# A change to a kernel

A Trainium2 kernel in Tile. Each change is traced through the code before it is run; then its result is given, and at the end why.

## The inputs

From the reference program:

~~~python
kernel_name = 'mk_perceiver_d1_seqx_r4_887c45'
~~~

The reference program's inputs, by name, type and shape:

~~~text
x: float32 [16, 64, 1024]
ctx_1024: float32 [16, 1601, 256]
mask_SxS2_ff0: float32 [64, 1601]
L0_attn_w_gate: float32 [2752, 1024]
L0_attn_w_up: float32 [2752, 1024]
L0_attn_w_down: float32 [1024, 2752]
L0_ffn_router_w: float32 [8, 1024]
L0_ffn_router_b: float32 [8]
L0_ffn_A: float32 [8, 16, 1024]
L0_ffn_Bm: float32 [8, 1024, 16]
~~~

## The kernel

This version passes the check below. Parts that the changes do not touch are left out, as marked.

~~~python
import math
from contextlib import ExitStack
import concourse.bass as bass
import concourse.tile as tile
from concourse import mybir
from concourse.masks import make_identity
from concourse._compat import with_exitstack
F32 = mybir.dt.float32
I32 = mybir.dt.int32
BF16 = mybir.dt.bfloat16
I16 = mybir.dt.int16
U8 = mybir.dt.uint8
I8 = mybir.dt.int8
AF = mybir.ActivationFunctionType
ALU = mybir.AluOpType
AX = mybir.AxisListType
PSUM = bass.MemoryType.PSUM
P = 128
B, S, D = 16, 64, 1024
T, C = 1601, 256
HD = 32
NT = B * S // P
NTC = (T + P - 1) // P
TL = T - (NTC - 1) * P
PARTS = [(0, 289), (289, 801), (801, 1089), (1089, T)]
NCH = len(PARTS)
I = 2752
IC = 344
NIC = I // IC
NH = D // P
NIB = (I + P - 1) // P
NCC = NIC // 2
NB = NIB // 2
PARTS_D = [(0, 3), (3, 6), (6, 9), (9, NB)]
HC = D // 2
WC = 3 * HC
GW, DW = NCC * (NH // 2) * IC, NB * HC
NU = 16
assert I % 2 == 0
K_ZERO = I // 2
E, R = 8, 16
SCALING = 8.0 / R
EPS = 1e-5
LOWEST = -3.0e38
@with_exitstack
def tile_perceiver_layer(
# ... lines 47 to 59 left out
):
    nc = tc.nc
    const = ctx.enter_context(tc.tile_pool(name="const", bufs=1))
    dram = ctx.enter_context(
        tc.tile_pool(name="dram", bufs=1, space=bass.MemoryType.DRAM)
    )
    small = ctx.enter_context(tc.tile_pool(name="small", bufs=4))
    ident = const.tile([P, P], F32, name="ident")
    make_identity(nc, ident)
    neg_half = const.tile([P, 1], F32, name="neg_half")
    nc.gpsimd.memset(neg_half, -0.5)
    x = {}
    class InOrder:
        def __init__(self, engine):
            self.engine = engine
        def __getattr__(self, op):
            def emit(*args, **kwargs):
                return tc.keep_in_program_order(getattr(self.engine, op)(*args, **kwargs))
            return emit
    pe, dve, act = InOrder(nc.tensor), InOrder(nc.vector), InOrder(nc.scalar)
    pool, sp_queue = InOrder(nc.gpsimd), InOrder(nc.sync)
    class Norm:
        def __init__(self, xt, name):
            self.xt, self.name = xt, name
            self.st = small.tile([P, 2, 6], F32, tag="st", name=f"st_{name}")
        def half(self, j):
            dve.bn_stats(self.st[:, j, :], self.xt[:, j * 512 : (j + 1) * 512])
        def end(self):
            name = self.name
            mv = small.tile([P, 2], F32, tag="mv", name=f"mv_{name}")
            dve.bn_aggr(mv, self.st)
            ve = small.tile([P, 1], F32, tag="ve", name=f"ve_{name}")
            dve.tensor_scalar(ve, mv[:, 1:2], EPS, None, ALU.add)
            rstd = small.tile([P, 1], F32, tag="rstd", name=f"rstd_{name}")
            pool.tensor_tensor(rstd, ve, neg_half, ALU.pow)
            self.mean, self.rstd = mv[:, 0:1], rstd
    early, late = ExitStack(), ExitStack()
    def new_pool(stack, name, bufs, side="left", space=bass.MemoryType.SB):
        return stack.enter_context(
            tc.tile_pool(name=name, bufs=bufs, side=side, space=space, reuse_waits="tile")
        )
    ps_o = new_pool(ctx, "ps_o", 1, "left", PSUM)
    ffn = ctx.enter_context(ExitStack())
    a1 = new_pool(early, "a1", 1)
    ktp = new_pool(early, "kT", 3)
    qtp = new_pool(early, "qT", 2)
    scp = new_pool(early, "sc", 2)
    xnp = new_pool(late, "xn", 1, "right")
    vp = new_pool(late, "v", 3, "right")
    ptp = new_pool(late, "pT", 8, "right")
    otp = new_pool(late, "oT", 2, "right")
    twp = new_pool(early, "tw", 3)
    xp = new_pool(late, "x", 3, "right")
    ps_s = new_pool(early, "ps_s", 1, "left", PSUM)
    ps_t = new_pool(early, "ps_t", 4, "right", PSUM)
    xs = [dram.tile([P, D], F32, tag=f"xs{i}", name=f"xs{i}") for i in range(NT)]
    ts = [
        dram.tile([4, P, w.shape[2]], F32, tag=f"ts{k}", name=f"ts{k}")
        for k, w in enumerate((wg, wu, wd))
    ]
    sums = {}
    def sum_columns(u):
        w, t = (wg, wu, wd)[u // NU], ts[u // NU]
        n = w.shape[2] // NU
        cols = slice(u % NU * n, (u % NU + 1) * n)
        return [q.rearrange("j p f -> p j f")[:, :, cols] for q in (w, t)], n
    def sums_in(u):
        (w, _), n = sum_columns(u)
        sums[u] = twp.tile([P, 4, DW // NU], F32, tag="tw", name=f"tw{u}")[:, :, :n]
        pool.dma_start(sums[u], w)
    def sums_made(u):
        b11, b12, b21, b22 = (sums[u][:, j, :] for j in range(4))
        pool.tensor_tensor(b12, b12, b11, ALU.subtract)
        pool.tensor_tensor(b22, b22, b12, ALU.subtract)
        pool.tensor_tensor(b11, b22, b11, ALU.subtract)
        pool.tensor_tensor(b21, b21, b22, ALU.subtract)
    def sums_out(u):
        (_, t), _ = sum_columns(u)
        pool.dma_start(t, sums[u])
    def load_x(i, parts=1):
        x[i] = xp.tile([P, D], F32, tag="x", name=f"x{i}")
        for j in range(parts):
            cols = slice(j * D // parts, (j + 1) * D // parts)
            sp_queue.dma_start(x[i][:, cols], x_in[i * P : (i + 1) * P, cols])
    mask2 = a1.tile([P, T], F32, name="mask2")
    qT, kv, oT, rs_tok = {}, {}, {}, {}
    def load_kv(b):
        kT = [ktp.tile([P, T], F32, tag="kT", name=f"kT{b}_{h}") for h in range(2)]
        v = [vp.tile([P, NTC, P], F32, tag="v", name=f"v{b}_{h}") for h in range(2)]
        full = (NTC - 1) * P
        for h in range(2):
            rows = ctx_t[b, h * P : (h + 1) * P]
            if b == h == 0:
                for t0, t1 in PARTS:
                    cols = slice(t0, t1)
                    sp_queue.dma_start(kT[h][:, cols], rows[:, cols])
                    for half in range(2):
                        sp_queue.dma_start(
                            mask2[half * S : (half + 1) * S, cols], mask[:, cols]
                        )
            else:
                sp_queue.dma_start(kT[h], rows)
        for h in range(2):
            cols = ctx_v[b, :, h * P : (h + 1) * P]
            sp_queue.dma_start(
                v[h][:, : NTC - 1, :], cols[:full].rearrange("(c p) d -> p c d", p=P)
            )
            sp_queue.dma_start(v[h][:TL, NTC - 1, :], cols[full:])
        kv[b] = kT, v
    def scaled_rows(i, norm, engine):
        xn = xnp.tile([P, 2, 4, 4, HD], F32, tag="xn", name=f"xn{i}")
        xv = x[i].rearrange("p (h g r d) -> p h r g d", h=2, g=4, r=4)
        for h in range(2):
            engine.tensor_scalar(
                xn[:, h], xv[:, h], norm.mean, norm.rstd, ALU.subtract, ALU.mult
            )
        return xn
    def turn_queries(i, xn, h):
        if h == 0:
            qT[i] = qtp.tile([P, 2, 2, 4, S], F32, tag="qt", name=f"qt{i}")
        pt = ps_t.tile([P, 4, P], F32, tag="pt", name=f"ptq{i}_{h}")
        for r in range(4):
            pe.transpose(pt[:, r, :], xn[:, h, r].rearrange("p g d -> p (g d)"), ident)
        act.activation(
            qT[i][:, h].rearrange("p b r s -> p r b s"),
            pt.rearrange("p r (b s) -> p r b s", b=2),
            AF.Copy, scale=1.0 / math.sqrt(HD),
        )
    class Group:
        def __init__(self, b, h, rh):
            self.b, self.h, self.rh = b, h, rh
            self.name = f"{b}_{h}_{rh}"
            self.sc, self.pT = {}, {}
        def scores(self, c, spare=False):
            b, h, rh = self.b, self.h, self.rh
            if c == 0:
                self.sc = [
                    scp.tile([P, T], F32, tag=f"sc{g}", name=f"sc{g}_{self.name}")
                    for g in range(4)
                ]
                self.mx = small.tile([P, 4, NCH], F32, tag="mx", name=f"mx_{self.name}")
                self.sums = small.tile([P, 4], F32, tag="sums", name=f"sums_{self.name}")
                if (h, rh) == (0, 1) and b + 1 < B:
                    load_kv(b + 1)
            t0, t1 = PARTS[c]
            homes = [[(ps_s, f"ps{g}"), (ps_t, "pt")] for g in range(3)]
            homes.append([(ps_t, "pt"), (ps_o, "po")])
            self.ps = []
            for g in range(4):
                home, tag = homes[g][spare]
                ps = home.tile([P, 512], F32, tag=tag, name=f"ps{g}_{self.name}_{c}")
                self.ps.append(ps)
            for g in range(4):
                rows = slice(g * HD, (g + 1) * HD)
                q = qT[b // 2][rows, h, b % 2, 2 * rh : 2 * rh + 2, :]
                pe.matmul(
                    self.ps[g][:, : t1 - t0],
                    q.rearrange("p r s -> p (r s)"),
                    kv[b][0][h][rows, t0:t1],
                    start=True,
                    stop=True,
                )
        def masked(self, c, heads=range(4)):
            t0, t1 = PARTS[c]
            for g in heads:
                dve.tensor_tensor_reduce(
                    out=self.sc[g][:, t0:t1],
                    in0=self.ps[g][:, : t1 - t0],
                    in1=mask2[:, t0:t1],
                    scale=1.0,
                    scalar=LOWEST,
                    op0=ALU.add,
                    op1=ALU.max,
                    accum_out=self.mx[:, g, c : c + 1],
                )
            if c == NCH - 1 and 2 in heads:
                self.nm = small.tile([P, 4], F32, tag="nm", name=f"nm_{self.name}")
                dve.tensor_reduce(self.nm, self.mx, AX.X, ALU.max, negate=True)
        def softmax(self, g):
            act.activation(
                self.sc[g], self.sc[g], AF.Exp, bias=self.nm[:, g : g + 1], scale=1.0,
                accum_out=self.sums[:, g : g + 1],
            )
        def turn(self, heads):
            copies, rest = [], None
            for g in heads:
                self.pT[g] = ptp.tile([P, NTC, P], F32, tag="pT", name=f"pT{g}_{self.name}")
            parts = [(g, q, q + 4) for g in heads for q in range(0, NTC - 1, 4)]
            for g, c0, c1 in parts + [(g, NTC - 1, NTC) for g in heads]:
                w = min(P, T - c0 * P)
                if w < P and rest:
                    pt = rest
                else:
                    pt = ps_t.tile([P, 4, P], F32, tag="pt", name=f"pt{g}_{self.name}_{c0}")
                k = 0
                if w < P:
                    k, rest = heads.index(g), pt
                for c in range(c0, c1):
                    pe.transpose(
                        pt[:w, k + c - c0, :], self.sc[g][:, c * P : c * P + w], ident
                    )
                copies.append(
                    (self.pT[g][:w, c0:c1, :], pt[:w, k : k + c1 - c0, :])
                )
            return copies
        def values(self, c0, c1):
            if c0 == 0:
                self.po = ps_o.tile([P, 512], F32, tag="po", name=f"po_{self.name}")
                self.po = self.po[:, :P]
            po, v = self.po, kv[self.b][1][self.h]
            for c in range(c0, c1):
                w = min(P, T - c * P)
                for g in range(4):
                    pe.matmul(
                        po[g * HD : (g + 1) * HD, :],
                        v[:w, c, g * HD : (g + 1) * HD],
                        self.pT[g][:w, c, :],
                        start=(c == 0),
                        stop=(c == NTC - 1),
                    )
        def keep(self):
            i, bb = self.b // 2, self.b % 2
            if bb == 0 and self.h == 0 and self.rh == 0:
                oT[i] = otp.tile([P, 2, 4, 2, S], F32, tag="oT", name=f"oT{i}")
                rs_tok[i] = small.tile([P, 2, 4, 4], F32, tag="rs", name=f"rs{i}")
            act.copy(
                oT[i][:, self.h, 2 * self.rh : 2 * self.rh + 2, bb, :],
                self.po.rearrange("p (r s) -> p r s", r=2),
            )
            for rl in range(2):
                dve.reciprocal(
                    rs_tok[i][bb * S : (bb + 1) * S, self.h, 2 * self.rh + rl, :],
                    self.sums[rl * S : (rl + 1) * S, :],
                )
    att = {}
    def finish_tile(i, h, home=ps_t, tag="pt"):
        if h == 0:
            att[i] = xnp.tile([P, 2, 4, 4, HD], F32, tag="xn", name=f"att{i}")
        rows = att[i][:, h]
        pt = home.tile([P, 4, P], F32, tag=tag, name=f"pto{i}_{h}")
        for r in range(4):
            pe.transpose(
                pt[:, r, :], oT[i][:, h, r].rearrange("p b s -> p (b s)"), ident
            )
        def add():
            pool.tensor_tensor(
                rows, rows, rs_tok[i][:, h].unsqueeze(3).to_broadcast([P, 4, 4, HD]),
                ALU.mult,
            )
            xv = x[i].rearrange("p (h g r d) -> p h r g d", h=2, g=4, r=4)
            pool.tensor_tensor(xv[:, h], xv[:, h], rows, ALU.add)
        return (rows, pt.rearrange("p r (g d) -> p r g d", g=4)), add
    load_x(0, 2)
    load_kv(0)
    groups = [Group(b, h, rh) for b in range(B) for h in range(2) for rh in range(2)]
    ng = len(groups)
    norm = Norm(x[0], "q0")
    for j in range(2):
        norm.half(j)
    norm.end()
    xn = scaled_rows(0, norm, dve)
    warm = ps_t.tile([P, 4, P], F32, tag="pt", name="warm")
    for _ in range(24):
        pe.transpose(warm[:, 0, :], ident, ident)
    for h in range(2):
        turn_queries(0, xn, h)
    for group, c in [(groups[0], c) for c in range(NCH)] + [(groups[1], c) for c in range(2)]:
        group.scores(c, spare=c % 2 == 1)
        if c % 2 == 0:
            for _ in range(4):
                pe.transpose(group.ps[3][:, 3 * P :], ident, ident)
        group.masked(c)
    for g in range(2):
        groups[0].softmax(g)
    first, first_xn = (xnp, otp), {}
    for n in range(ng):
        i, m = n // 8 + 1, n % 8
        group = groups[n]
        last = n == ng - 1
        if m == 2 and i < NT:
            load_x(i)
        if m == 4 and n > 8:
            sp_queue.dma_start(xs[i - 2], x[i - 2])
        if n == ng - 3:
            for j in range(2):
                x[j] = xp.tile([P, D], F32, tag="x", name=f"x{j}_f")
                sp_queue.dma_start(x[j], xs[j])
        for d in range(2):
            add = None
            long = (groups[n + 1], 2 * d + 1) if n + 1 < ng and n + d > 0 else None
            short = (groups[n + 1 + d], 2 - 2 * d) if n + 1 + d < ng else None
            if long:
                long[0].scores(long[1])
            if i < NT and d == 1 and m >= 6:
                turn_queries(i, xn, m - 6)
            if n > 8 and 3 <= 2 * m + d <= 4:
                copy, add = finish_tile(i - 2, 1 - d)
                act.copy(*copy)
            copies = group.turn((2 * d, 2 * d + 1))
            on_act = 3 if last else 5
            for copy in copies[:on_act]:
                act.copy(*copy)
            if long:
                long[0].masked(long[1], (3, 0, 1, 2))
            for copy in copies[on_act:]:
                dve.tensor_copy(*copy)
            if short:
                short[0].scores(short[1])
                short[0].masked(short[1])
            if d == 0:
                for g in (2, 3):
                    group.softmax(g)
            elif n + 1 < ng:
                for g in range(2):
                    groups[n + 1].softmax(g)
            if add:
                add()
            if n > 0:
                groups[n - 1].values(*((0, NTC // 2), (NTC // 2, NTC))[d])
                if d == 1:
                    groups[n - 1].keep()
            if i < NT:
                if (m, d) == (4, 0):
                    norm = Norm(x[i], f"q{i}")
                if (m, d) in ((4, 0), (5, 0)):
                    norm.half(m - 4)
                if (m, d) == (5, 1):
                    norm.end()
                    xn = scaled_rows(i, norm, pool)
            if d == 1 and 0 <= n - 3 < 3 * NU:
                sums_made(n - 3)
                sums_out(n - 3)
            if d == 1 and 0 <= n - 2 < 3 * NU:
                sums_in(n - 2)
            if last:
                xn = first[d].tile([P, D], F32, tag=("xn", "oT")[d], name=f"xn_f{d}")
                norm = Norm(x[d], f"f{d}")
                norm.half(0)
                norm.half(1)
                norm.end()
                dve.tensor_scalar(xn, x[d], norm.mean, norm.rstd, ALU.subtract, ALU.mult)
                first_xn[d] = xn
    early.close()
    ring = new_pool(ffn, "ring", 6)
    hsp = new_pool(ffn, "hS", 2)
    sp = {0: new_pool(ffn, "s0", 2)}
    ps_g = new_pool(ffn, "ps_g", 5, "left", PSUM)
    ps_x = new_pool(ffn, "ps_x", 2, "right", PSUM)
    tmu, tmv = new_pool(ffn, "tmu", 2), new_pool(ffn, "tmv", 3)
    selp = mp = rp = sump = xdp = ra_sb = bm_sb = rb_sb = ra_sums = lower = marks = None
    def attention_over():
        nonlocal selp, mp, rp, sump, xdp, ra_sb, bm_sb, rb_sb, ra_sums, lower, marks
        late.close()
        sp[1] = new_pool(ffn, "s1", 4)
        sump = new_pool(ffn, "S1", 1)
        xdp = new_pool(ffn, "xd", 1)
        selp = new_pool(ffn, "sel", 1)
        mw = new_pool(ffn, "moe_w", 1)
        mp = new_pool(ffn, "moe", 1)
        rp = new_pool(ffn, "route", 2)
        marks = ps_o.tile([P, 512], F32, tag="po", name="marks").bitcast(I32)
        ra_sb = mw.tile([P, NH, E + E * R], F32, name="ra_sb")
        nc.scalar.dma_start(ra_sb, ra)
        bm_sb = mw.tile([E * R, D], F32, name="bm_sb")
        nc.scalar.dma_start(bm_sb, bm)
        rb_sb = mw.tile([P, E], F32, name="rb_sb")
        nc.scalar.dma_start(rb_sb, router_b.to_broadcast([P, E]))
        ra_sums = mw.tile([P, E + E * R], F32, name="ra_sums")
        lower = mw.tile([P, E, E], F32, name="lower")
# ... lines 429 to 431 left out
    def px_tile(shape, name):
        return ps_x.tile(shape, F32, tag="px", name=name)
# ... lines 434 to 438 left out
    PRODUCTS = {
# ... lines 440 to 442 left out
    ORDER = [6, 1, 2, 5, 7, 3, 4]
    def weight_part(k, quarter, c0, c1, name):
        w = ring.tile([P, WC], F32, tag="w", name=name)[:, : c1 - c0]
        summed, q = quarter
        home = ts[k] if summed else (wg, wu, wd)[k]
        nc.sync.dma_start(w, home[q, :, c0:c1])
        return w
    def quad_turned(src, dst, rank, name, after, takes=None):
        box, px = {}, plan.hold("px")
        def turn():
            pt = px_tile([P, 4, P], f"pt_{name}")
            for j in range(4):
                pe.transpose(pt[:, j, :], src()[:, j * P : (j + 1) * P], ident)
            box["pt"] = pt
        def copy():
            act.copy(dst(), box["pt"])
        t = add("PE", 0.55, turn, after, rank, takes=(px, takes))
        return add("ACT", 0.55, copy, [t], 0, frees=px)
    def measured(rows, junk, rank, name, after, margin=0.0, on_dve=0):
        box = {}
        def one(tag):
            box[tag] = small.tile([P, 1], F32, tag=tag, name=f"{tag}_{name}")
            return box[tag]
        def stats(j, last):
            if not last:
                box["st"] = small.tile([P, 2, 6], F32, tag="st", name=f"st_{name}")
            dve.bn_stats(box["st"][:, j, :], rows()[:, j * 512 : (j + 1) * 512])
            if last:
                mv = small.tile([P, 2], F32, tag="mv", name=f"mv_{name}")
                dve.bn_aggr(mv, box["st"])
                dve.tensor_scalar(one("ve"), mv[:, 1:2], EPS, None, ALU.add)
                dve.tensor_scalar(one("minus"), mv[:, 0:1], -1.0, None, ALU.mult)
        def mean():
            act.activation(
                junk(), rows(), AF.Copy, scale=-1.0 / D, accum_out=one("minus")
            )
        def squares():
            act.activation(
                junk(), rows(), AF.Square, bias=box["minus"], scale=1.0,
                accum_out=one("sq"),
            )
        def power():
            if not on_dve:
                pool.tensor_scalar(one("ve"), box["sq"], 1.0 / D, EPS, ALU.mult, ALU.add)
            pool.tensor_tensor(one("rstd"), box["ve"], neg_half, ALU.pow)
        if on_dve:
            j = on_dve - 1
            t = add("DVE", 0.7, lambda: stats(j, False), after[j : j + 1], rank)
            t = add("DVE", 1.25, lambda: stats(1 - j, True), after + [t], rank)
            return box, add("POOL", 0.6, power, [t], rank)
        t = add("ACT", 1.25, mean, after, rank, margin=margin)
        t = add("ACT", 1.25, squares, [t], rank)
        return box, add("POOL", 0.9, power, [t], rank)
    def normed(rows, xn, rank, name, after, margin=0.0):
        box, t = measured(rows, xn, rank, name, after, margin)
        def shift():
            box["shift"] = small.tile([P, 1], F32, tag="shift", name=f"shift_{name}")
            pool.tensor_tensor(box["shift"], box["minus"], box["rstd"], ALU.mult)
        def scale():
            act.activation(xn(), rows(), AF.Identity, bias=box["shift"], scale=box["rstd"])
        t = add("POOL", 0.3, shift, [t], rank)
        return add("ACT", 1.1, scale, [t], rank)
    def widen(k, n, pair, rank, name, first, gated):
        i1, i2 = pair
        done = {i: [None] * NIC for i in pair}
        for c in range(NCC):
            box = {}
            banks = {p: plan.hold("pg") for p in ORDER}
            held_u, opening = plan.hold("u"), plan.hold("opening")
            def unit(p, c=c, box=box):
                factor, quarter = PRODUCTS[p]
                w = weight_part(
                    k, quarter, c * 4 * IC, (c + 1) * 4 * IC, f"w_{name}_{c}_{p}"
                )
                pg = ps_g.tile([P, HC], F32, tag="pg", name=f"pg_{name}_{c}_{p}")
                box[p] = pg[:, :IC]
                for j in range(NH // 2):
                    pe.matmul(
                        box[p], hS[n][:, factor, j, :], w[:, j * IC : (j + 1) * IC],
                        start=(j == 0), stop=(j == NH // 2 - 1),
                    )
            def home(i, half, c=c):
                return s[i][:, (half * NCC + c) * IC : (half * NCC + c + 1) * IC]
            def summed(dst, q0, q1, box=box, c=c, home=home):
                if dst == "u":
                    box[dst] = tmu.tile([P, HC], F32, tag="u", name=f"u_{name}_{c}")[:, :IC]
                elif dst not in box and not gated:
                    box[dst] = home(*dst)
                elif dst not in box:
                    box[dst] = tmv.tile([P, IC], F32, tag="v", name=f"v_{name}_{c}_{dst}")
                if q1:
                    dve.tensor_tensor(box[dst], box[q0], box[q1], ALU.add)
                else:
                    act.copy(box[dst], box[q0])
            def end(dst, box=box, home=home):
                rows = home(*dst)
                if gated:
                    pool.tensor_tensor(rows, rows, box[dst], ALU.mult)
                else:
                    act.activation(rows, rows, AF.Silu)
            def sum_task(args, deps, frees=(), takes=None, engine="DVE", f=summed):
                return add(
                    engine, 0.44, lambda: f(*args), deps, 0, takes=takes, frees=frees
                )
            def ended(dst, dep, frees=None, c=c, f=end):
                i, half = dst
                done[i][half * NCC + c] = add(
                    "POOL" if gated else "ACT", 0.9 if gated else 0.44, lambda: f(dst),
                    [dep] + (gated or []), 0, frees=frees,
                )
            t = {}
            for j, p in enumerate(ORDER):
                t[p] = add(
                    "PE", 2.32, lambda p=p, f=unit: f(p),
                    first(p) + ([t[ORDER[j - 1]]] if j else []), rank,
                    takes=(banks[p], None if j else opening),
                    frees=(
                        opening if p == 7 else None,
                        held_h[n] if (k, c, p) == (1, NCC - 1, 4) else None,
                    ),
                )
            c11, c12, c21, c22 = (i1, 0), (i1, 1), (i2, 0), (i2, 1)
            held = {q: plan.hold("v") if gated else None for q in (c11, c12, c21, c22)}
            t["p1"] = sum_task((c11, 1, None), [t[1]], banks[1], held[c11], "ACT")
            t["u"] = sum_task(("u", 6, c11), [t["p1"], t[6]], banks[6], held_u)
            t["11"] = sum_task((c11, 2, c11), [t["u"], t[2]], banks[2])
# ... lines 569 to 580 left out
    def gate(pair, n, rank, after):
        i1, i2 = pair
        engine, name, cost = (dve, "DVE", 0.62) if n == 0 else (pool, "POOL", 1.25)
        turned, ahead = [], 5 if n else rank
        held_h[n] = plan.hold("hS")
        def quarters(q):
            if n not in hS:
                hS[n] = hsp.tile([P, 7, NH // 2, P], F32, tag="hS", name=f"hS{n}")
            return hS[n][:, q]
        for i in pair:
            def start(i=i):
                s[i] = sp[i % 6 > 1].tile([P, NIB * P], F32, tag="s", name=f"s{i}")
                pool.memset(s[i][:, I:], 0.0)
                if i not in first_xn:
                    nc.sync.dma_start(s[i][:, D : 2 * D], xs[i])
            t = add("POOL", 0.1, start, after(i), rank)
            if i not in first_xn:
                t = normed(
                    lambda i=i: s[i][:, D : 2 * D], lambda i=i: s[i][:, :D], ahead,
                    f"f{i}", [t], 15.0,
                )
            for half, q in enumerate((A11, A12) if i == i1 else (A21, A22)):
                turned.append(
                    quad_turned(
                        lambda i=i, half=half: first_xn.get(i, s[i])[
                            :, half * HC : (half + 1) * HC
                        ],
                        lambda q=q: quarters(q), ahead, f"f{i}_{half}", [t] + turned[:1],
                        None if turned else held_h[n],
                    )
                )
        def summed(dst, q0, q1, op):
            return lambda: engine.tensor_tensor(
                *(hS[n][:, q].rearrange("p k t -> p (k t)") for q in (dst, q0, q1)), op
            )
        hs[n] = turned
        t11, t12, t21, t22 = turned
        t1 = add(name, cost, summed(S1, A21, A22, ALU.add), [t21, t22], ahead)
        t2 = add(name, cost, summed(S2, S1, A11, ALU.subtract), [t1, t11], ahead)
        t3 = add(name, cost, summed(S3, A11, A21, ALU.subtract), [t1, t11], ahead)
        t4 = add(name, cost, summed(S4, A12, S2, ALU.subtract), [t2, t12], ahead)
        ready = {1: t11, 2: t12, 3: t4, 4: t22, 5: t1, 6: t2, 7: t3}
        return widen(0, n, pair, rank, f"g{n}", lambda p: [ready[p]] + (p == 6) * [t1, t3], None)
    def drop_small(pair, n, gated, after, up):
        box = {}
        def magnitudes():
            for j, i in enumerate(pair):
                a[j] = selp.tile([P, I], F32, tag=f"a{j}", name=f"a{i}")
                rank = selp.tile([P, I], I16, tag=f"rank{j}", name=f"rank{n}_{j}")
                box[f"rank{j}"], box[f"keep{j}"] = rank, rank.bitcast(BF16)
                dve.tensor_scalar(
                    a[j].bitcast(I32), s[i][:, :I].bitcast(I32), 0x7FFFFFFF, None,
                    ALU.bitwise_and,
                )
            box["junk0"] = selp.tile([P, I], U8, tag="junk0", name=f"junk{n}")
            for j in range(2):
                box[f"sign{j}"] = selp.tile([P, I], I8, tag=f"sign{j}", name=f"sign{n}_{j}")
            cand = small.tile([P, 2], I32, tag="cand", name=f"cand{n}")
            dve.memset(cand, 1 << 30)
            box["cand"] = cand
            box["over"] = small.tile([P, 2], F32, tag="over", name=f"over{n}")
        t = add("DVE", 3.4, magnitudes, gated[pair[0]] + gated[pair[1]] + after, 1)
        upped = up([t])
        for bit in range(30, -1, -1):
            def below():
                dve.tensor_scalar(
                    box["junk0"], a[0], box["cand"][:, 0:1].bitcast(F32),
                    float(-K_ZERO), ALU.is_lt, ALU.add,
                    accum_out=box["over"][:, 0:1],
                )
            def signs():
                act.activation(
                    box["sign1"], a[1], AF.Sign, bias=box["cand"][:, 1:2].bitcast(F32),
                    scale=-1.0, accum_out=box["over"][:, 1:2],
                )
            def settle(bit=bit):
                gone = marks[:, 2 * bit : 2 * bit + 2]
                dve.tensor_scalar(
                    gone, box["over"], 0.0, float(1 << bit), ALU.is_ge, ALU.mult
                )
                cand = small.tile([P, 2], I32, tag="cand", name=f"cand{n}_{bit}")
                dve.scalar_tensor_tensor(
                    cand, box["cand"], (1 << bit) >> 1, gone,
                    ALU.bitwise_or, ALU.bitwise_xor,
                )
                box["cand"] = cand
                box["over"] = small.tile([P, 2], F32, tag="over", name=f"over{n}_{bit}")
            t0 = add("DVE", 3.15, below, [t], 3)
            t1 = add("ACT", 2.8, signs, [t], 3)
            t = add("DVE", 0.35, settle, [t0, t1], 1)
        def sign_sums(j, what):
            box[what] = small.tile([P, 1], F32, tag=what, name=f"{what}{n}")
            act.activation(
                box[f"sign{j}"], a[j], AF.Sign, bias=box["cand"][:, j : j + 1].bitcast(F32),
                scale=-1.0, accum_out=box[what],
            )
        def square_sums():
            box["unequal"] = small.tile([P, 1], F32, tag="unequal", name=f"unequal{n}")
            act.activation(
                box["sign1"], box["sign1"], AF.Square, accum_out=box["unequal"]
            )
        def one_short():
            thr1 = box["cand"][:, 1:2]
            step = small.tile([P, 1], I32, tag="step", name=f"step{n}")
            dve.tensor_scalar(
                step, box["unequal"], box["trial"], float(2 * (I - K_ZERO)),
                ALU.subtract, ALU.is_gt,
            )
            dve.tensor_tensor(thr1, thr1, step, ALU.add)
# ... lines 690 to 697 left out
        for j, i in enumerate(pair):
            def ranks(h, j=j):
                cols = slice(h * I // 2, (h + 1) * I // 2)
                thr = box["cand"][:, j : j + 1].bitcast(F32)
                equal = box["junk0"][:, cols]
                dve.tensor_scalar(equal, a[j][:, cols], thr, None, ALU.is_equal)
                dve.tensor_tensor_scan(
                    box[f"rank{j}"][:, cols], equal, equal, 0.0, ALU.add, ALU.max
                )
            def limits(j=j):
                rank = box[f"rank{j}"]
                ties = small.tile([P, 2], F32, tag="ties", name=f"ties{n}_{j}")
                last = [rank[:, (h + 1) * I // 2 - 1 : (h + 1) * I // 2] for h in range(2)]
                some = small.tile([P, 1], F32, tag="some", name=f"some{n}_{j}")
                dve.tensor_scalar(some, last[0], box[f"bal{j}"], None, ALU.subtract)
                dve.tensor_scalar(
                    ties[:, 0:1], last[1], some, 0.5, ALU.add, ALU.mult
                )
                dve.tensor_tensor(ties[:, 1:2], ties[:, 0:1], last[0], ALU.subtract)
                box[f"ties{j}"] = ties
            def keep(h, j=j):
                cols = slice(h * I // 2, (h + 1) * I // 2)
                dve.scalar_tensor_tensor(
                    box[f"keep{j}"][:, cols], box[f"rank{j}"][:, cols],
                    box[f"ties{j}"][:, h : h + 1], box[f"sign{j}"][:, cols],
                    ALU.is_gt, ALU.is_gt,
                )
# ... lines 725 to 728 left out
            for h in range(2):
                t = add("DVE", 1.75, lambda h=h, f=keep: f(h), [t], 2)
            kept[i] = []
            for c in range(NCC):
                def zero(c=c, i=i, j=j):
                    rows, keep = (
                        q[:, :I].rearrange("p (h c) -> p h c", h=2)[
                            :, :, c * IC : (c + 1) * IC
                        ]
                        for q in (s[i], box[f"keep{j}"])
                    )
                    pool.tensor_tensor(rows, rows, keep, ALU.mult)
                deps = [t, upped[i][c], upped[i][NCC + c]]
                kept[i].append(add("POOL", 2.4, zero, deps, 0))
# ... lines 743 to 745 left out
    def turned(pair, rank, upped):
        done = {i: [] for i in pair}
        for q in range(0, NIB, 4):
            n = min(4, NIB - q)
            chunks = range(q * P // IC, min(NIC - 1, ((q + n) * P - 1) // IC) + 1)
            for i in pair:
                box, px = {}, plan.hold("px")
                def turn(q=q, n=n, i=i, box=box):
                    pt = px_tile([P, 4, P], f"ptd_{i}_{q}")
                    for c in range(q, q + n):
                        pe.transpose(
                            pt[:, c - q, :], s[i][:, c * P : (c + 1) * P], ident
                        )
                    box["pt"] = pt
                def copy(q=q, n=n, i=i, box=box):
                    act.copy(
                        s[i][:, q * P : (q + n) * P],
                        box["pt"][:, :n, :].rearrange("p c t -> p (c t)"),
                    )
                t = add(
# ... lines 766 to 769 left out
    def down(pair, n, rank, turns):
# ... lines 771 to 774 left out
        held_u, opening = plan.hold("u"), plan.hold("opening")
        def rows(quarter, j):
            b0, b1 = PARTS_D[j]
            if quarter == S1:
                return box["S1"][:, b0 * P : b1 * P]
            i, half = {
                A11: (i1, 0), S2: (i1, 0), A12: (i1, 1), S4: (i1, 1), S3: (i2, 0),
                A22: (i2, 1),
            }[quarter]
            return s[i][:, (half * NB + b0) * P : (half * NB + b1) * P]
        def turned(i, half, j):
            b0, b1 = PARTS_D[j]
            return turns[i][half * NB + b0 : half * NB + b1]
        def summed(j, dst, q0, q1, op):
            if dst == S1 and "S1" not in box:
                box["S1"] = sump.tile([P, NB * P], F32, tag="S1", name=f"S1_{n}")
            pool.tensor_tensor(rows(dst, j), rows(q0, j), rows(q1, j), op)
        def unit(p, j):
            quarter, weight = PRODUCTS[p]
            b0, b1 = PARTS_D[j]
            if j == 0:
                box[p] = ps_g.tile([P, HC], F32, tag="pg", name=f"pd_{n}_{p}")
            if p == 1 and j == 0:
                for i in pair:
                    x[i] = xdp.tile([P, D], F32, tag=f"x{i % 2}", name=f"xd{i}")
# ... lines 800 to 807 left out
        def task(engine, cost, f, args, deps, rank=0, **kw):
            return add(engine, cost, lambda: f(*args), deps, rank, **kw)
        def sum_tasks(dst, q0, q1, op, deps):
            return [
                task(
                    "POOL", 1.0, summed, (j, dst, q0, q1, op), deps(j), rank,
                    takes=held_s if (dst, j) == (S1, 0) else None,
                )
                for j in range(len(PARTS_D))
            ]
        def start_u():
            box["u"] = tmu.tile([P, HC], F32, tag="u", name=f"u_d{n}")
            act.copy(box["u"], box[1])
        def end_u():
            dve.tensor_tensor(box["u"], box[6], box["u"], ALU.add)
        def to_x(i, half, what, engine):
            xo = x[i][:, half * HC : (half + 1) * HC]
            engine.tensor_tensor(xo, box[what], xo, ALU.add)
        sums = {
            5: sum_tasks(
                S1, A21, A22, ALU.add, lambda j: turned(i2, 0, j) + turned(i2, 1, j)
            )
        }
        sums[7] = sum_tasks(
            S3, A11, A21, ALU.subtract, lambda j: [sums[5][j]] + turned(i1, 0, j)
        )
        t, parts = {}, []
        def product(p, ready):
            t[p] = []
            for j, (b0, b1) in enumerate(PARTS_D):
                deps = ready(j) + parts[-1:]
                t[p].append(
                    task(
                        "PE", 0.865 * (b1 - b0), unit, (p, j), deps, rank,
                        takes=() if j else (banks[p], opening if p == 1 else None),
                        frees={(6, 0): opening, (6, len(PARTS_D) - 1): held_s}.get((p, j)),
                    )
                )
                parts.append(t[p][-1])
        product(1, lambda j: turned(i1, 0, j))
        sums[6] = sum_tasks(
            S2, S1, A11, ALU.subtract, lambda j: [t[1][j], sums[5][j], sums[7][j]]
        )
# ... lines 851 to 854 left out
        sums[3] = sum_tasks(
            S4, A12, S2, ALU.subtract, lambda j: [t[2][j], t[6][j], sums[6][j]]
        )
# ... lines 858 to 861 left out
        def added(q, what, frees=(), engine="DVE"):
            deps = ([ends[q]] if q in ends else []) + t[what][-1:]
            ends[q] = task(
                engine, 0.6 if engine == "DVE" else 1.25, to_x,
                (*rows_of[q], what, dve if engine == "DVE" else pool), deps, frees=frees,
            )
# ... lines 868 to 880 left out
    def experts(i, after):
        box = {}
        urgent, kind = -(i == NT - 1), "pg" if i >= NT - 2 else "px"
        def bank(shape, name):
            if kind == "px":
                return px_tile(shape, name)
            return ps_g.tile([P, HC], F32, tag="pg", name=name)[:, : shape[1]]
        def row(name, width=E):
            return rp.tile([P, width], F32, tag=name, name=f"{name}_{i}")
        def h3T():
            if "xT" not in box:
                xT = sump.tile([P, NB * P], F32, tag="S1", name=f"xT{i}")
                box["xT"] = xT[:, :D].rearrange("p (c t) -> p c t", c=NH)
            return box["xT"]
        def logits():
            pl = bank([P, E + E * R], f"pl{i}")
            for k in range(NH):
                pe.matmul(
                    pl, h3T()[:, k, :], ra_sb[:, k, :],
                    start=(k == 0), stop=(k == NH - 1),
                )
            box["pl"] = pl
        def biased():
            lg, nm = row("lg"), row("nm", 1)
            adj = mp.tile([P, E + E * R], F32, tag=f"hw{i % 2}", name=f"adj{i}")
            dve.scalar_tensor_tensor(
                adj, ra_sums, norm["minus"], box["pl"], ALU.mult, ALU.add
            )
            dve.scalar_tensor_tensor(
                lg, adj[:, :E], norm["rstd"], rb_sb, ALU.mult, ALU.add
            )
            box["adj"] = adj
            dve.tensor_reduce(nm, lg, AX.X, ALU.max, negate=True)
            box.update(lg=lg, nm=nm)
        def exponentials():
            p = row("p")
            act.activation(p, box["lg"], AF.Exp, bias=box["nm"], scale=1.0)
            box["p"] = p
        def choose():
            lg = box["lg"]
            ahead, same = (
                mp.tile([P, E, E], F32, tag=f"{tag}{i % 2}", name=f"{tag}{i}")
# ... lines 923 to 933 left out
        def weigh():
            wt = row("wt")
            dve.scalar_tensor_tensor(wt, box["count"], 1.5, box["p"], ALU.is_lt, ALU.mult)
            hw = box["adj"][:, E:].rearrange("p (e r) -> p e r", e=E)
            dve.tensor_tensor(
                hw,
                hw,
                wt.unsqueeze(2).to_broadcast([P, E, R]),
                ALU.mult,
            )
            box["wt"] = wt
        def normaliser():
            den, rden, factor = row("den", 1), row("rden", 1), row("norm", 1)
            dve.tensor_reduce(den, box["wt"], AX.X, ALU.add)
            dve.reciprocal(rden, den)
            dve.tensor_scalar(factor, rden, SCALING, norm["rstd"], ALU.mult, ALU.mult)
            box["norm"] = factor
        def turn():
            ph = bank([P, P], f"ph{i}")
            pe.transpose(ph, box["adj"][:, E:], ident)
            box["ph"] = ph
        def copy():
            hwT = mp.tile([E * R, P], F32, tag="hwT", name=f"hwT{i}")
            act.copy(hwT, box["ph"])
            box["hwT"] = hwT
        norm, t = measured(
            lambda: x[i], lambda: s[i][:, :D], 1, f"m{i}", after,
            on_dve=(1 + i % 2) * (i >= NT - 2),
        )
# ... lines 963 to 977 left out
            def busy():
                pt = bank([P, P], "busy")
                for _ in range(24):
                    pe.transpose(pt, ident, ident)
# ... lines 982 to 993 left out
            def back(j=j, cols=cols):
                py = bank([P, 512], f"py{i}_{j}")
                pe.matmul(py, box["hwT"], bm_sb[:, cols], start=True, stop=True)
                box["py", j] = py
            def result(j=j, cols=cols):
                dve.scalar_tensor_tensor(
                    s[i][:, cols], box["py", j], box["norm"], x[i][:, cols],
                    ALU.mult, ALU.add,
                )
                nc.sync.dma_start(out[i * P : (i + 1) * P, cols], s[i][:, cols])
# ... lines 1004 to 1012 left out
    def end():
        for h in range(2):
            copy, add = finish_tile(NT - 1, h, ps_x, "px")
            act.copy(*copy)
            add()
        nc.sync.dma_start(xs[NT - 1], x[NT - 1])
        attention_over()
# ... lines 1020 to 1022 left out
    def sum_blocks():
        dve.tensor_reduce(ra_sums, ra_sb.rearrange("p k e -> p e k"), AX.X, ALU.add)
    def sum_rows():
        ones = mp.tile([P, P], F32, tag="hwT", name="ones")
        pool.memset(ones, 1.0)
        box_ra["px"] = px_tile([P, E + E * R], "px_ra")
        pe.matmul(box_ra["px"], ones, ra_sums, start=True, stop=True)
# ... lines 1030 to 1050 left out
class Plan:
    class Hold:
        def __init__(self, kind):
            self.kind, self.freed_by = kind, None
    class Task:
        def __init__(self, engine, cost, emit, deps, rank, takes, margin):
            self.engine, self.cost, self.emit = engine, cost, emit
            self.deps, self.rank, self.takes, self.margin = list(deps), rank, takes, margin
            self.end = None
    def __init__(self, buffers):
        self.buffers, self.tasks = buffers, []
        self.hold = self.Hold
    def add(self, engine, cost, emit, deps, rank, takes=None, frees=None, margin=0.0):
        holds, frees = (
            [hold for hold in (h if isinstance(h, tuple) else (h,)) if hold]
            for h in (takes, frees)
        )
        task = self.Task(engine, cost, emit, deps, rank, holds, margin)
        for hold in frees:
            hold.freed_by = task
        self.tasks.append(task)
        return task
    def run(self):
        hop = 0.1
        waiting = {e: [] for e in ("PE", "DVE", "ACT", "POOL")}
        for n, task in enumerate(self.tasks):
            task.key = (task.rank, n)
            waiting[task.engine].append(task)
        for tasks in waiting.values():
            tasks.sort(key=lambda task: task.key)
        free = dict.fromkeys(waiting, 0.0)
        taken = {kind: [] for kind in self.buffers}
        now, left = 0.0, len(self.tasks)
        def done(task, engine):
            hops = hop * (task.engine != engine)
            return task.end is not None and task.end + hops <= now + 1e-9
        def free_of(hold):
            held, count = taken[hold.kind], self.buffers[hold.kind]
            return len(held) < count or done(held[-count].freed_by, "")
# ... lines 1090 to 1123 left out
):
# ... lines 1125 to 1133 left out
    def wide(w):
        w = np.asarray(w).reshape(2, NCC, IC, 2, NH // 2, P)
        return w.transpose(3, 0, 5, 1, 4, 2).reshape(4, P, GW)
# ... lines 1137 to 1150 left out
    for name, a in laid_out.items():
# ... lines 1152 to 1154 left out
        args.append(nc.dram_tensor(f"in_{name}_dram", a.shape, dt, kind="ExternalInput").ap())
    args.append(nc.dram_tensor("out_0_dram", (B * S, D), F32, kind="ExternalOutput").ap())
# ... lines 1157 to 1161 left out
~~~

## The check

Each version is built for the chip and then run in the instruction-level simulator with its race detector on. The run must end, and the outputs must be finite and agree with the reference within bounds. A version can fail by a data race, a semaphore race, a deadlock, NaN or inf, wrong values, a read of memory that it has not written, or a refusal by the build. The simulator fills memory that was never written with NaN and refuses most reads of bytes that still belong to an earlier tile. Tile gives a tile its slot at its first write; tiles of one tag take their slots in the order in which the code first writes them, while other ready work may be reordered; a deadlock over slots is found when the kernel is built.

## Change 1, to the kernel above

~~~diff
--- before.py
+++ after.py
@@ -22,7 +22,7 @@
 NT = B * S // P
 NTC = (T + P - 1) // P
 TL = T - (NTC - 1) * P
-PARTS = [(0, 289), (289, 801), (801, 1089), (1089, T)]
+PARTS = [(0, 512), (512, 1024), (1024, 1536), (1536, T)]
 NCH = len(PARTS)
 I = 2752
 IC = 344
@@ -103,10 +103,10 @@
     a1 = new_pool(early, "a1", 1)
     ktp = new_pool(early, "kT", 3)
     qtp = new_pool(early, "qT", 2)
-    scp = new_pool(early, "sc", 2)
+    scp = [new_pool(early, "sc", 2), new_pool(early, "sc_late", 3)]
     xnp = new_pool(late, "xn", 1, "right")
     vp = new_pool(late, "v", 3, "right")
-    ptp = new_pool(late, "pT", 8, "right")
+    ptp = new_pool(late, "pT", 6, "right")
     otp = new_pool(late, "oT", 2, "right")
     twp = new_pool(early, "tw", 3)
     xp = new_pool(late, "x", 3, "right")
@@ -189,19 +189,36 @@
         def __init__(self, b, h, rh):
             self.b, self.h, self.rh = b, h, rh
             self.name = f"{b}_{h}_{rh}"
-            self.sc, self.pT = {}, {}
+            self.sc, self.pT, self.rest = {}, {}, {}
+        def rests(self, heads):
+            for g in heads:
+                self.rest[g] = ps_t.tile(
+                    [P, 512], F32, tag="pt", name=f"rest{g}_{self.name}"
+                )
+                self.product(g, NCH - 1, self.rest[g])
+        def product(self, g, c, out):
+            b, h, rh = self.b, self.h, self.rh
+            t0, t1 = PARTS[c]
+            rows = slice(g * HD, (g + 1) * HD)
+            q = qT[b // 2][rows, h, b % 2, 2 * rh : 2 * rh + 2, :]
+            pe.matmul(
+                out[:, : t1 - t0],
+                q.rearrange("p r s -> p (r s)"),
+                kv[b][0][h][rows, t0:t1],
+                start=True,
+                stop=True,
+            )
         def scores(self, c, spare=False):
             b, h, rh = self.b, self.h, self.rh
             if c == 0:
                 self.sc = [
-                    scp.tile([P, T], F32, tag=f"sc{g}", name=f"sc{g}_{self.name}")
+                    scp[g // 2].tile([P, T], F32, tag=f"sc{g}", name=f"sc{g}_{self.name}")
                     for g in range(4)
                 ]
                 self.mx = small.tile([P, 4, NCH], F32, tag="mx", name=f"mx_{self.name}")
                 self.sums = small.tile([P, 4], F32, tag="sums", name=f"sums_{self.name}")
                 if (h, rh) == (0, 1) and b + 1 < B:
                     load_kv(b + 1)
-            t0, t1 = PARTS[c]
             homes = [[(ps_s, f"ps{g}"), (ps_t, "pt")] for g in range(3)]
             homes.append([(ps_t, "pt"), (ps_o, "po")])
             self.ps = []
@@ -210,21 +227,14 @@
                 ps = home.tile([P, 512], F32, tag=tag, name=f"ps{g}_{self.name}_{c}")
                 self.ps.append(ps)
             for g in range(4):
-                rows = slice(g * HD, (g + 1) * HD)
-                q = qT[b // 2][rows, h, b % 2, 2 * rh : 2 * rh + 2, :]
-                pe.matmul(
-                    self.ps[g][:, : t1 - t0],
-                    q.rearrange("p r s -> p (r s)"),
-                    kv[b][0][h][rows, t0:t1],
-                    start=True,
-                    stop=True,
-                )
-        def masked(self, c, heads=range(4)):
+                self.product(g, c, self.ps[g])
+        def masked(self, c, heads=(3, 0, 1, 2)):
             t0, t1 = PARTS[c]
             for g in heads:
+                ps = self.rest[g] if c == NCH - 1 else self.ps[g]
                 dve.tensor_tensor_reduce(
                     out=self.sc[g][:, t0:t1],
-                    in0=self.ps[g][:, : t1 - t0],
+                    in0=ps[:, : t1 - t0],
                     in1=mask2[:, t0:t1],
                     scale=1.0,
                     scalar=LOWEST,
@@ -232,9 +242,13 @@
                     op1=ALU.max,
                     accum_out=self.mx[:, g, c : c + 1],
                 )
-            if c == NCH - 1 and 2 in heads:
+        def maxima(self, j):
+            if j == 0:
                 self.nm = small.tile([P, 4], F32, tag="nm", name=f"nm_{self.name}")
-                dve.tensor_reduce(self.nm, self.mx, AX.X, ALU.max, negate=True)
+            heads = slice(2 * j, 2 * j + 2)
+            dve.tensor_reduce(
+                self.nm[:, heads], self.mx[:, heads], AX.X, ALU.max, negate=True
+            )
         def softmax(self, g):
             act.activation(
                 self.sc[g], self.sc[g], AF.Exp, bias=self.nm[:, g : g + 1], scale=1.0,
@@ -323,12 +337,19 @@
         pe.transpose(warm[:, 0, :], ident, ident)
     for h in range(2):
         turn_queries(0, xn, h)
-    for group, c in [(groups[0], c) for c in range(NCH)] + [(groups[1], c) for c in range(2)]:
-        group.scores(c, spare=c % 2 == 1)
-        if c % 2 == 0:
-            for _ in range(4):
-                pe.transpose(group.ps[3][:, 3 * P :], ident, ident)
+    for j, (group, c) in enumerate(
+        [(groups[0], c) for c in range(NCH - 1)] + [(groups[1], 0)]
+    ):
+        if j == 2:
+            group.rests((0, 1))
+        group.scores(c, spare=j % 2 == 1)
+        if j == 2:
+            group.rests((2, 3))
         group.masked(c)
+        if j == 2:
+            group.masked(NCH - 1, range(4))
+            for half in range(2):
+                group.maxima(half)
     for g in range(2):
         groups[0].softmax(g)
     first, first_xn = (xnp, otp), {}
@@ -344,47 +365,56 @@
             for j in range(2):
                 x[j] = xp.tile([P, D], F32, tag="x", name=f"x{j}_f")
                 sp_queue.dma_start(x[j], xs[j])
+        after = groups[n + 1 : n + 3] + [None, None]
         for d in range(2):
             add = None
-            long = (groups[n + 1], 2 * d + 1) if n + 1 < ng and n + d > 0 else None
-            short = (groups[n + 1 + d], 2 - 2 * d) if n + 1 + d < ng else None
-            if long:
-                long[0].scores(long[1])
-            if i < NT and d == 1 and m >= 6:
+            if i < NT and d == 0 and m >= 6:
                 turn_queries(i, xn, m - 6)
+            ahead, c = (after[0], 1) if d == 0 else (after[1], 0)
+            if d == 1 and after[0]:
+                after[0].rests((2, 3))
+            if ahead:
+                ahead.scores(c)
             if n > 8 and 3 <= 2 * m + d <= 4:
                 copy, add = finish_tile(i - 2, 1 - d)
                 act.copy(*copy)
             copies = group.turn((2 * d, 2 * d + 1))
-            on_act = 3 if last else 5
+            on_act = 3 if last else 5 - d
             for copy in copies[:on_act]:
                 act.copy(*copy)
-            if long:
-                long[0].masked(long[1], (3, 0, 1, 2))
+            if d == 1 and after[0]:
+                after[0].masked(NCH - 1, (2, 3))
+            if ahead:
+                ahead.masked(c)
+            if d == 1 and after[0]:
+                after[0].maxima(1)
             for copy in copies[on_act:]:
                 dve.tensor_copy(*copy)
-            if short:
-                short[0].scores(short[1])
-                short[0].masked(short[1])
             if d == 0:
                 for g in (2, 3):
                     group.softmax(g)
-            elif n + 1 < ng:
-                for g in range(2):
-                    groups[n + 1].softmax(g)
+                if after[0]:
+                    after[0].rests((0, 1))
+                    after[0].scores(2)
+                    after[0].masked(NCH - 1, (0, 1))
+                    after[0].masked(2, (0, 1))
+                    after[0].maxima(0)
+                    after[0].masked(2, (3, 2))
+                if n > 0:
+                    groups[n - 1].values(0, NTC)
+                    groups[n - 1].keep()
+            if after[0]:
+                after[0].softmax(d)
             if add:
                 add()
-            if n > 0:
-                groups[n - 1].values(*((0, NTC // 2), (NTC // 2, NTC))[d])
-                if d == 1:
-                    groups[n - 1].keep()
             if i < NT:
                 if (m, d) == (4, 0):
                     norm = Norm(x[i], f"q{i}")
-                if (m, d) in ((4, 0), (5, 0)):
-                    norm.half(m - 4)
-                if (m, d) == (5, 1):
+                if m == 4:
+                    norm.half(d)
+                if (m, d) == (4, 1):
                     norm.end()
+                if (m, d) == (5, 0):
                     xn = scaled_rows(i, norm, pool)
             if d == 1 and 0 <= n - 3 < 3 * NU:
                 sums_made(n - 3)
~~~

### Trace

1. The diff, hunk by hunk.
- `PARTS` becomes (0,512), (512,1024), (1024,1536), (1536,1601), so the widths are 512, 512, 512 and 65.
- `scp` becomes two pools: `sc` (2 slots) and `sc_late` (3 slots). `ptp` goes from 8 to 6.
- `Group` gains `rest`, `rests` and `product`. `scp[g // 2]` chooses the pool.
- `masked` reads `rest[g]` for the last chunk, and its default head order is 3,0,1,2.
- `maxima(j)` replaces the one reduce into `nm`.
- The prologue runs j=0..3 and drops the filler transposes into `ps[3]`.
- The main loop is reordered: chunk order, `values` in one go at d=0, `keep` at d=0, `softmax(d)`, `turn_queries` at d=0, and earlier norm steps.

2. Space. Left: heads 2 and 3 get one more score tile each, T*4 = 6404 bytes, about 6432 padded, so +12864. Right: two fewer `pT` tiles, 13*128*4 = 6656 each, so -13312. The sum falls by about 448 bytes. PSUM stays ps_o 1 + ps_s 3 + ps_t 4 = 8 banks. A 512-wide fp32 product is exactly one bank, which the Trainium skill's PSUM page gives as the limit of one matmul. No refusal here.

3. Is every chunk written before it is used? Take group n+1. Chunk 0 is done at iteration n-1, d=1 (`ahead, c = ... (after[1], 0)`), and for group 1 in the prologue. Chunk 1 is done at n, d=0. `rests((0, 1))`, `scores(2)`, `masked(NCH - 1, (0, 1))` and `masked(2, (0, 1))` follow, so `maxima(0)` reads heads 0,1 over four written columns of `mx`. Heads 3,2 of chunk 2 follow. At d=1, `rests((2, 3))`, `masked(NCH - 1, (2, 3))` and `maxima(1)` complete heads 2,3. `softmax(0)` at n,d=0 and `softmax(1)` at n,d=1 come after `maxima(0)`; `softmax(2)` and `softmax(3)` come at n+1,d=0, after `maxima(1)`. Group 0 gets chunks 0,1,2 and the rests at j≤2, both maxima, then softmaxes 0,1 after the loop and 2,3 at n=0. Complete.

4. Can `self.ps` be stale? `scores(2)` replaces the list only after `masked(1)` was emitted. The rests live in their own dict, untouched by `scores`. Group n+2's chunk 0 at d=1 belongs to a different object. Each read names the intended bank.

5. The `pt` ring has 4 slots; is there a cycle in the prologue? At j=2 PE writes rest0, rest1, ps3, rest2, then rest3 needs a fifth. ps3's reader is the first instruction of `masked(2)` (order 3,0,1,2), and its matmul precedes rest2 on PE. DVE has only `masked(1)` before it. It therefore frees a slot without needing rest3, and `masked(3)` then frees the rests. j=3 takes three `pt` plus `po`, whose earlier use at j=1 was read by `masked(1)`. Closed.

6. The same ring in a middle trip, d=0. PE order: possibly ptq, then ps3, possibly the finish tile, seven turn banks, rest0, rest1, ps3 of chunk 2. The first turn banks drain through five ACT copies; ps3 drains by the first `masked(1)` instruction; the remaining three copies are next on DVE. None waits on later PE work. At d=1: rest2, rest3, ps3, the optional finish tile, seven turn banks. DVE starts with `masked(3, (2,3))`, which frees two slots, then masks chunk 0, then does its copies; ACT does four copies. The queue drains.

7. Does masking chunk 0 of group n+2 at n,d=1 find score slots? sc0/sc1 have two: groups n+1 and n, and group n's heads 0,1 were transposed at d=0, ahead on PE. sc2/sc3 have three: n, n+1 and n+2, where n-1 was transposed at n-1,d=1. So DVE need not wait for the current `turn((2,3))`, which itself needs DVE to free `pt`. With two slots that would be a loop; the third slot breaks it.

8. Are six `pT` slots enough? Turning heads 0,1 of group n holds four from n-1 plus two. `groups[n - 1].values(0, NTC)` follows on PE and releases four before heads 2,3 are turned. All of n-1's copies were emitted by n-1,d=1. Maximum held is six. At n=63 `values` of group 62 still runs at d=0; the last group's own use lies in lines left out, and the signature of `values` is unchanged.

9. `po` has one slot: `values` writes, `keep` copies it out on ACT in the same half. The quadrants per head and the start flags are unaltered. ACT's `keep` copy waits only for PE work already emitted.

10. Query timing: group 8i's chunk 0 now runs at m=6,d=1. `turn_queries(i, xn, 0)` moved to m=6,d=0, ahead of it; half h=1 arrives at m=7,d=0, in time for group 8i+2, first scored at next m=0,d=1. xn is made at (5,0) after `norm.end()` at (4,1) and both halves in m=4. `xn` shares one slot with `att`, whose uses end at m=2. Ordered.

11. The in-order SP queue: `load_kv(b+1)` is emitted at iteration 4b-1,d=1. kT(b+1)_0 takes the slot of kT(b-1)_1, last read at 4b-2,d=1. kT(b+1)_1 waits for kTb_0, last read by `rests((2,3))` of group 4b+1 at 4b,d=1; v(b+1)_1 waits for `values` of group 4b+1 at 4b+2,d=0. `load_x` at 8k+2 queues behind that, and its reader is at 8k+4. kT(b+1)_0 is first needed at 4b+2,d=1. No loop.

12. Tail: at n=62 `after` is [group 63, None, ...], so d=1 has no `ahead` but still does the rests. At n=63 both are None; softmaxes 2,3 still run. `first` allocations are unchanged.

13. Operand legality: `masked` has one PSUM input plus `mask2`; `maxima` reduces [P,2,4] to [P,2] in SBUF. The four row tiles of `product` write separate banks, so the row-tile collision that the PSUM page warns of does not arise.

14. Weighing: no fault found. The riskiest access is masking group n+2's chunk 0 while group n's late heads are still to be turned; `new_pool(early, "sc_late", 3)` closes it. Remaining risk is in unseen lines and the builder's handling of slots. The forecast is that the version passes.

Verdict before the run: it passes the check (chance of passing: 86 in 100).

### Result

The version passed the check. It also gave the right result on a Trainium2 chip.

## Why change 1 passed

A near version failed with a data race:

~~~text
PsumBankConflict: PSUM bank conflict (core 0): PE WRITE(rest0_0_0_0_232) and the earlier PE WRITE(rest0_0_0_0_232) both use PSUM bank 5, partitions 0-31, and nothing orders them: the earlier instruction is PE instruction #41 and engine PE is only synchronized with PE instructions through #40. PSUM collision: two Tensor Engine matmuls from different row tiles (stationary operands at SBUF partitions 0 and 64, tiling mode 32x128) write the same PSUM bank quadrant (partitions 0-127 and 0-127) without ordering. The PE array runs different row tiles of one tiling mode concurrently; on trn2 this is NRT error 1004 (PSUM_COLLISION) at 4 or more fp32 columns per matmul and silently wrong sums at 1-2 c [cut]
~~~

From that version to this one (the hunks that bear on the fault; 5 others are left out):

~~~diff
--- before.py
+++ after.py
@@ -190,5 +190,23 @@
             self.b, self.h, self.rh = b, h, rh
             self.name = f"{b}_{h}_{rh}"
-            self.sc, self.pT = {}, {}
+            self.sc, self.pT, self.rest = {}, {}, {}
+        def rests(self, heads):
+            for g in heads:
+                self.rest[g] = ps_t.tile(
+                    [P, 512], F32, tag="pt", name=f"rest{g}_{self.name}"
+                )
+                self.product(g, NCH - 1, self.rest[g])
+        def product(self, g, c, out):
+            b, h, rh = self.b, self.h, self.rh
+            t0, t1 = PARTS[c]
+            rows = slice(g * HD, (g + 1) * HD)
+            q = qT[b // 2][rows, h, b % 2, 2 * rh : 2 * rh + 2, :]
+            pe.matmul(
+                out[:, : t1 - t0],
+                q.rearrange("p r s -> p (r s)"),
+                kv[b][0][h][rows, t0:t1],
+                start=True,
+                stop=True,
+            )
         def scores(self, c, spare=False):
             b, h, rh = self.b, self.h, self.rh
@@ -209,30 +227,10 @@
                 ps = home.tile([P, 512], F32, tag=tag, name=f"ps{g}_{self.name}_{c}")
                 self.ps.append(ps)
-            def product(g, c, out):
-                t0, t1 = PARTS[c]
-                rows = slice(g * HD, (g + 1) * HD)
-                q = qT[b // 2][rows, h, b % 2, 2 * rh : 2 * rh + 2, :]
-                pe.matmul(
-                    out[:, : t1 - t0],
-                    q.rearrange("p r s -> p (r s)"),
-                    kv[b][0][h][rows, t0:t1],
-                    start=True,
-                    stop=True,
-                )
-            if c == NCH - 2:
-                self.rest = [
-                    ps_t.tile([P, 2, TL], F32, tag="pt", name=f"rest{j}_{self.name}")
-                    for j in range(2)
-                ]
-                for g in range(2):
-                    product(g, NCH - 1, self.rest[g][:, 0, :])
             for g in range(4):
-                product(g, c, self.ps[g])
-            if c == NCH - 2:
-                for g in range(2, 4):
-                    product(g, NCH - 1, self.rest[g % 2][:, 1, :])
-        def masked(self, c):
-            def part(g, c, ps):
-                t0, t1 = PARTS[c]
+                self.product(g, c, self.ps[g])
+        def masked(self, c, heads=(3, 0, 1, 2)):
+            t0, t1 = PARTS[c]
+            for g in heads:
+                ps = self.rest[g] if c == NCH - 1 else self.ps[g]
                 dve.tensor_tensor_reduce(
                     out=self.sc[g][:, t0:t1],
~~~

The place that could most easily break is the 65-column tail chunk. Each head's score matmul uses only 32 SBUF rows, `rows = slice(g * HD, (g + 1) * HD)`, so the four heads are four row tiles of the PE array. The rule, from the Trainium skill's PSUM page and repeated by the message, is that writes from different row tiles of one tiling mode into one bank and quadrant need ordering, which PE queue order does not give.

The near version allocated two tiles `[P, 2, TL]` for four heads. Heads 0 and 1 wrote `self.rest[g][:, 0, :]`, and heads 2 and 3 wrote `self.rest[g % 2][:, 1, :]`. Heads 0 and 2 therefore shared `rest0`. The message fits exactly: both writes are to `rest0_0_0_0_232`, bank 5, with stationary operands at partitions 0 and 64. Disjoint columns did not help.

Here `rests` gives each head `self.rest[g] = ps_t.tile([P, 512], ...)`, which is a whole bank. A slot is reused only after `masked` has read the tile, so the next writer is ordered through DVE. The extra `pt` demand is met by splitting the rests into pairs and masking them early.

This version passed on the simulator and on a chip. No run of the near version on a chip is shown.

The trace in hindsight. Step 13 decided it: "The four row tiles of `product` write separate banks". It closes the near version's fault, though in one line and without naming which tiles might have shared a bank.

Step 7's "With two slots that would be a loop" is a guess. At d=1, `ps3` and three turn banks fill `pt`, and the four ACT copies free four more. All seven turn banks could then fit without a DVE copy if any free slot may be taken. Its account of the three slots actually present is right.

The other counts hold on recount: eight PSUM banks, seven turn banks with eight copies, six `pT` tiles, and five `pt` tiles at j=2. The pass settles the doubts about slots in steps 5 to 8 and 11. Step 2's 6432 bytes is 6404 rounded up to a multiple of 32; step 8 leaves the last group's own use to lines that are left out.

To carry over. When small matmul outputs are packed into shared PSUM tiles, list each matmul's stationary start partition and its bank. Outputs from different row tiles of one tiling mode that would meet in one bank and quadrant need separate banks or quadrants, or a real wait or an explicit drain between them, even at disjoint columns.
